# A change to a kernel

A Trainium2 kernel in raw Bass. Each change is traced through the code before it is run; then its result is given, and at the end why.

## The inputs

From the reference program:

~~~python
kernel_name = 'mk_early_fusion_embed_d2_tok_img768_r4_6aa579'
~~~

The reference program's inputs, by name, type and shape:

~~~text
x: float32 [4, 3, 64, 64]
x_txt: int32 [4, 77]
mask_BS_i0_1: int32 [4, 77]
L0_tok_W0: float32 [64, 48]
L0_tok_b0: float32 [64]
L0_tok_W1: float32 [64, 192]
L0_tok_b1: float32 [64]
L0_tok_W2: float32 [64, 768]
L0_tok_b2: float32 [64]
L0_tok_Wf: float32 [192, 192]
L0_tok_bf: float32 [192]
L0_tok_idx0: int32 [4096]
L0_tok_idx1: int32 [1024]
L0_tok_idx2: int32 [256]
L0_txt_word_emb: float32 [30522, 192]
L0_txt_pos_emb3: float32 [3, 192]
L0_txt_type_emb: float32 [2, 192]
L0_txt_emb_ln_g: float32 [192]
L0_txt_emb_ln_b: float32 [192]
L0_txt_Wq: float32 [2, 192, 192]
L0_txt_bq: float32 [2, 192]
L0_txt_Wk: float32 [2, 192, 192]
L0_txt_bk: float32 [2, 192]
L0_txt_Wv: float32 [2, 192, 192]
L0_txt_bv: float32 [2, 192]
L0_txt_Wo: float32 [2, 192, 192]
L0_txt_bo: float32 [2, 192]
L0_txt_ln1_g: float32 [2, 192]
L0_txt_ln1_b: float32 [2, 192]
L0_txt_W1: float32 [2, 192, 768]
L0_txt_b1: float32 [2, 768]
L0_txt_W2: float32 [2, 768, 192]
L0_txt_b2: float32 [2, 192]
L0_txt_ln2_g: float32 [2, 192]
L0_txt_ln2_b: float32 [2, 192]
L0_txt_Wg: float32 [192, 192]
L0_txt_bg: float32 [192]
L0_txt_pos_emb2: float32 [128, 192]
L0_txt_type_emb2: float32 [2, 192]
L0_txt_norm_g: float32 [192]
L0_txt_norm_b: float32 [192]
L0_attn_Wq: float32 [192, 192]
L0_attn_bq: float32 [192]
L0_attn_Wk: float32 [192, 192]
L0_attn_bk: float32 [192]
L0_attn_Wv: float32 [192, 192]
L0_attn_bv: float32 [192]
L0_attn_Wo: float32 [192, 192]
L0_attn_bo: float32 [192]
L0_ffn_gate_weight: float32 [16, 192]
L0_ffn_Wg: float32 [16, 768, 192]
L0_ffn_Wu: float32 [16, 768, 192]
L0_ffn_Wd: float32 [16, 192, 768]
L0_ffn_Ws_g: float32 [384, 192]
L0_ffn_Ws_u: float32 [384, 192]
L0_ffn_Ws_d: float32 [192, 384]
L1_attn_mu: float32 [12, 192]
L1_attn_val_w: float32 [192, 192]
L1_attn_val_b: float32 [192]
L1_attn_w1: float32 [192, 768]
L1_attn_b1: float32 [768]
L1_attn_w2: float32 [768, 192]
L1_attn_b2: float32 [192]
L1_attn_ln_g: float32 [192]
L1_attn_ln_b: float32 [192]
L1_ffn_Wg: float32 [192, 8]
L1_ffn_W1: float32 [8, 192, 768]
L1_ffn_b1: float32 [8, 768]
L1_ffn_W2: float32 [8, 768, 192]
L1_ffn_b2: float32 [8, 192]
~~~

## The kernel

This version passes the check below. Parts that the changes do not touch are left out, as marked.

~~~python
from contextlib import ExitStack, contextmanager
import concourse.bass as bass
from concourse import mybir
ALU = mybir.AluOpType
ACT = mybir.ActivationFunctionType
AX = mybir.AxisListType
F32 = mybir.dt.float32
I32 = mybir.dt.int32
U32 = mybir.dt.uint32
I8 = mybir.dt.int8
BF16 = mybir.dt.bfloat16
B = 4
IMG_TOK = 256
TXT_TOK = 77
SEQ = IMG_TOK + TXT_TOK
N = B * SEQ
D = 192
# ... lines 18 to 25 left out
DH = D // HEADS
# ... lines 27 to 44 left out
XD = 256
WG, WU, WB, WD = 0, FF, 2 * FF, 3 * FF
# ... lines 47 to 51 left out
SLOTB = 128
NSB = (N + E1 * (SLOTB - 1)) // SLOTB
# ... lines 54 to 65 left out
        sb = lambda n, s, d=F32: ctx.enter_context(nc.sbuf_tensor(n, s, d))
# ... lines 67 to 76 left out
    def k(self, name, rows=128):
        o, n = KC[name]
        return self.konst[0:rows, o:o + n]
# ... lines 80 to 90 left out
def signals(nc, stage, *names, soft=()):
    with ExitStack() as s:
        sems = [s.enter_context(nc.semaphore(f"{stage}_{n}")) for n in names]
        yield sems
        with nc.Block() as block:
            @block.gpsimd
            def _(pool):
                for run in runs([x.num for n, x in zip(names, sems) if n in soft]):
# ... lines 99 to 101 left out
def bc(ap, n, at):
    shape = list(ap.shape)
    return ap.unsqueeze(at).to_broadcast(shape[:at] + [n] + shape[at:])
def layer_norm(m, name, src, dst, nblk, blk, eps, gamma=None, beta=None, background=None,
# ... lines 106 to 111 left out
    with signals(nc, name, "mean", "centred", "squared", "var", "std", "recip", "spread", "normed", "affine",
                 "loaded") as (mean, centred, squared, var, std, recip, spread, normed, affine, loaded):
        with nc.Block() as block:
            if loads:
                @block.sync
                def _(sp):
                    for to, source in loads:
                        sp.dma_start(to, source).then_inc(loaded, 16)
# ... lines 120 to 179 left out
            def _(dve):
# ... lines 181 to 185 left out
                def norm(j):
# ... lines 187 to 190 left out
                    nc.vector.tensor_tensor(out, m.cen[:, :, cols], bc(ps[0:Q, BANKS + j % BANKS, 0:blk], C, 1),
                                            ALU.mult).then_inc(normed, 1)
# ... lines 193 to 212 left out
class Patches:
    GATHERS = 2 * 16 + 8 + 2
    def __init__(self, m, ctx, loaded, gathered):
        sb = lambda n, s, d=F32: ctx.enter_context(m.nc.sbuf_tensor(n, s, d))
# ... lines 217 to 224 left out
    def gather(self, pool, upto):
        pool.wait_ge(self.loaded, 16)
        for k in range(self.done, upto):
            src, dst = self.targets[k]
            pool.indirect_dma_start(dst, None, self.m.d[src],
                                    bass.IndirectOffsetOnAxis(ap=self.idx[:, k:k + 1], axis=0))\
                .then_inc(self.gathered, 16)
        self.done = upto
# ... lines 233 to 236 left out
        sb = lambda n, s, d=F32: ctx.enter_context(nc.sbuf_tensor(n, s, d))
# ... lines 238 to 354 left out
    before = SLOTS[:SLOTS.index((kind, i))]
# ... lines 356 to 358 left out
        sb = lambda n, s, d=F32: ctx.enter_context(m.nc.sbuf_tensor(n, s, d))
# ... lines 360 to 373 left out
        self.add = sb("txt_add", [Q + 1, 4, D])
# ... lines 375 to 390 left out
def text_stage(m, patches, xs, s_fill):
    nc, ps = m.nc, m.ps
    with ExitStack() as ctx:
# ... lines 394 to 399 left out
        with signals(nc, "txt", "ids", "const", "pos", "wa0", "vecs", "wm0", "wl1", "last", "rows0", "rows1", "rows2",
# ... lines 401 to 404 left out
                     soft=("rows0", "rows1", "rows2", "types")) as (
# ... lines 406 to 411 left out
            with nc.Block() as block:
                @block.sync
                def _(sp):
# ... lines 415 to 447 left out
                    for k in range(5):
                        sp.dma_start(fill[:, 19 * k:19 * (k + 1), :], bc(zeros[:, :], 19, 1)).then_inc(s_fill, 16)
                @block.gpsimd
                def _(pool):
# ... lines 452 to 455 left out
                    for g in range(WTILES):
                        for r in range(3):
                            pool.indirect_dma_start(v.e[:, g * 3 + r, :], None, m.d["word_emb"],
                                                    bass.IndirectOffsetOnAxis(ap=v.tri[:, r * 3 + g:r * 3 + g + 1],
                                                                              axis=0)).then_inc(s_rows[g], 16)
# ... lines 461 to 465 left out
                    for b in range(B):
                        pool.indirect_dma_start(v.aux[:, b, :], None, m.d["type2"],
                                                bass.IndirectOffsetOnAxis(ap=v.tt[:, b:b + 1], axis=0))\
# ... lines 469 to 472 left out
                    for r in (0, 2):
                        pool.tensor_tensor(v.keep[:, r, :], v.keep[:, r, :], v.keep[:, 1, :], ALU.mult)\
                            .then_inc(s_set, 1)
                    pool.wait_ge(s_ty, 16 * B)
                    pool.tensor_tensor(v.aux[:, :, :], v.aux[:, :, :], bc(v.pos2[:, :], B, 1), ALU.add)\
                        .then_inc(s_set, 1)
                    patches.gather(pool, Patches.GATHERS)
                    pool.wait_ge(s_set, 5)
                    for g in range(WTILES):
# ... lines 482 to 485 left out
                        for c in range(C):
                            pool.tensor_tensor(v.kept[:, c, :, :],
                                               x[0:Q, c, at(i):at(i) + GT].rearrange("p (r n) -> p r n", r=3),
                                               v.keep[:, :, g * WT:(g + 1) * WT], ALU.mult).then_inc(s_kept, 1)
# ... lines 490 to 637 left out
                def _(act):
                    def std(sem, k, kind, n, rows, done):
                        act.wait_ge(sem, k)
                        nc.scalar.activation(v.rs[0:rows, kind, 0:n], v.mv[0:rows, kind, 0:n, 1], ACT.Sqrt, bias=eps)\
# ... lines 642 to 724 left out
                def _(dve):
                    n = [0]
                    def link(ins):
                        n[0] += 1
                        ins.then_inc(s_v, 1)
                        dve.wait_ge(s_v, n[0])
                    def stats(kind, parts, done):
# ... lines 732 to 735 left out
                        for r in range(len(parts)):
                            ins = nc.vector.bn_aggr(v.mv[0:rows, kind, r, :], v.st[0:rows, r, :])
                        ins.then_inc(done, 1)
                    def norm(kind, parts, to, std, k, done):
                        rows = parts[0].shape[0]
                        rs = v.rs[0:rows, kind, 0:len(parts)]
                        dve.wait_ge(std, k)
                        link(nc.vector.reciprocal(rs, rs))
                        for r, part in enumerate(parts):
                            ins = nc.vector.tensor_scalar(to[r], part, v.mv[0:rows, kind, r, 0:1], rs[:, r:r + 1],
                                                          ALU.subtract, ALU.mult)
                        ins.then_inc(done, 1)
                    def scores(i):
# ... lines 749 to 752 left out
                        for q in range(3):
                            ins = nc.vector.tensor_tensor(v.prod[:, q, :, :], bc(v.qkv[:, g, q, 0:D], 3, 1),
                                                          v.qkv[:, g, :, D:2 * D], ALU.mult)
# ... lines 756 to 760 left out
                        for k in range(3):
                            ins = nc.vector.tensor_scalar(s[:, :, k, :], s[:, :, k, :], DH ** -0.5,
                                                          v.kbias[:, k * 3 + g:k * 3 + g + 1], ALU.mult, ALU.add)
                        link(ins)
                        link(nc.vector.tensor_reduce(v.red[:, :, :], s.rearrange("p q k h -> p q h k"), AX.X, ALU.max))
                        nc.vector.tensor_tensor(s, s, bc(v.red[:, :, :], 3, 2), ALU.subtract).then_inc(s_sc, 1)
                    def values(i):
# ... lines 768 to 772 left out
                        link(nc.vector.tensor_tensor(s, s, bc(v.red[:, :, :], 3, 2), ALU.mult))
                        for q in range(3):
                            ins = nc.vector.tensor_tensor(
                                v.prod[:, q, :, :].rearrange("p k (h d) -> p k h d", d=DH), bc(s[:, q, :, :], DH, 3),
                                v.qkv[:, g, :, 2 * D:3 * D].rearrange("p k (h d) -> p k h d", d=DH), ALU.mult)
# ... lines 778 to 787 left out
                    link(nc.vector.tensor_scalar(v.kbias[:, :], v.kbias[:, :], -1.0, 10000.0, ALU.add, ALU.mult))
                    nc.vector.memset(v.kbias[:, 3:6], 0.0)
                    dve.wait_ge(s_pos, 32)
                    link(nc.vector.tensor_tensor(v.pos3[:, :, :], v.pos3[:, :, :], bc(v.type0[:, :], 3, 1), ALU.add))
# ... lines 792 to 809 left out
                    for i in range(GL):
# ... lines 811 to 819 left out
                        if i >= 3:
# ... lines 821 to 825 left out
                            for c in range(C):
                                nc.vector.tensor_tensor(v.gx[:, :, c, 1 + g * WT:1 + (g + 1) * WT], v.kept[:, c, :, :],
                                                        m.cen[:, c, 0:GT].rearrange("p (r n) -> p r n", r=3), ALU.mult)\
# ... lines 829 to 836 left out
HQ = 4
# ... lines 838 to 841 left out
def attention0(m):
    nc, ps = m.nc, m.ps
    xq = m.cen
    with ExitStack() as ctx:
        sb = lambda n, s, d=F32: ctx.enter_context(nc.sbuf_tensor(n, s, d))
# ... lines 847 to 853 left out
        x8 = sb("a0_x8", [Q, C, N], I8)
# ... lines 855 to 896 left out
        with signals(nc, "a0", "max", "all", "scale", "set", "bo", "bias", "quant", "xq", "proj", "qk", "value", "ve",
# ... lines 898 to 909 left out
            with nc.Block() as block:
                @block.gpsimd
                def _(pool):
# ... lines 913 to 916 left out
                    pool.partition_all_reduce(scale[:, 0:1], scale[:, 1:2], Q, bass.bass_isa.ReduceOp.max)\
# ... lines 918 to 1065 left out
                def _(dve):
                    def quantise(b):
                        cols = slice(b * SEQ, (b + 1) * SEQ)
                        nc.vector.tensor_scalar(x8[:, :, cols], m.x[0:Q, :, cols], scale[:, 1:2], None, ALU.mult)\
                            .then_inc(s_q8, 1)
                        dve.wait_ge(s_q8, b + 1)
                        nc.vector.tensor_scalar(xq[:, :, cols], x8[:, :, cols], scale[:, 0:1], None, ALU.mult)\
# ... lines 1073 to 1079 left out
                    nc.vector.tensor_scalar(scale[:, 0:1], scale[:, 0:1], 1.0 / 127.0, 1e-8, ALU.mult, ALU.max)\
# ... lines 1081 to 1085 left out
                    for s in sorted(fill):
# ... lines 1087 to 1098 left out
                        for u in fill[s]:
# ... lines 1100 to 1104 left out
                            elif u[0] == "turn":
# ... lines 1106 to 1115 left out
                                to = cr[:, b % 2, :, ch * HQ * DH:(ch + 1) * HQ * DH]
                                nc.vector.tensor_tensor(to.rearrange("p t (h d) -> p t h d", d=DH), t4[:, :, :, 0:DH],
                                                        bc(rd[:, :, :], DH, 3), ALU.mult).then_inc(s_nm, 1)
# ... lines 1119 to 1126 left out
def pick_tokens(m, x_rows, y_rows, ids, vals, wgu, wd, gw, early_weights, zr):
    nc, ps = m.nc, m.ps
    with ExitStack() as ctx:
        sb = lambda n, s, d=F32: ctx.enter_context(nc.sbuf_tensor(n, s, d))
# ... lines 1131 to 1138 left out
        xr = sb("pk_xr", [RT, TILES, XD])
# ... lines 1140 to 1142 left out
        with signals(nc, "pk", "score", "sig", "turned", "rows", "zero", "stored", "gu", "silu", "up", "hid",
                     "down", "downc", "round", "order", "best", "topf") as (
                s_sc, s_sg, s_tn, s_r, s_z, s_st, s_gu, s_si, s_up, s_h, s_d, s_dc, s_v, s_o, s_b, s_tf):
            with nc.Block() as block:
# ... lines 1147 to 1215 left out
                def _(act):
# ... lines 1217 to 1225 left out
                    for t in range(TILES):
                        act.wait_ge(s_tn, t + 1)
                        nc.scalar.copy(xr[:, t, 0:D], ps[0:RT, 4 + t % 2, 0:D])
                        nc.scalar.copy(xr[:, t, D:XD], ps[0:RT, 4 + t % 2, 128:D]).then_inc(s_r, 1)
# ... lines 1230 to 1243 left out
                def _(pool):
                    pool.memset(zr[:, :, :], 0.0).then_inc(s_z, 1)
                    for u in range(NBLK * FSC):
# ... lines 1247 to 1251 left out
                        nc.gpsimd.tensor_tensor(g[:, j % 2, f, :], sg[:, u % 2, :], su[:, u % 2, :], ALU.mult)\
# ... lines 1253 to 1256 left out
                def _(dve):
                    n = [0]
                    def link(ins):
                        n[0] += 1
                        ins.then_inc(s_v, 1)
                        dve.wait_ge(s_v, n[0])
# ... lines 1263 to 1279 left out
                    for k, (_, _, at, to) in enumerate(PLACES):
                        r, slot = slice(at, to), min(k, 1)
# ... lines 1282 to 1285 left out
                        link(nc.vector.scalar_tensor_tensor(step[r, k, :], number2, float(HALF), number,
                                                            ALU.add, ALU.subtract))
                        link(nc.vector.tensor_tensor(step[r, k, :], step[r, k, :], less[r, k, :], ALU.mult))
                        if k < 2:
                            nc.vector.tensor_tensor(ids[r, k, :], step[r, k, :], number, ALU.add)
def run_experts(m, x_rows, y_rows, ids, vals, w, s_wu, s_wd, yr, s_yl):
# ... lines 1292 to 1294 left out
    with ExitStack() as ctx:
        sb = lambda n, s, d=F32: ctx.enter_context(nc.sbuf_tensor(n, s, d))
        xg = sb("ex_xg", [128, 4, 2, XD])
# ... lines 1298 to 1305 left out
        with signals(nc, "ex", "gath0", "gath1", "gath2", "gath3", "turned", "xt", "up", "silu", "hid", "main", "tail",
                     "out", "scat0", "scat1", soft=("gath0", "gath1", "gath2", "gath3", "scat0", "scat1")) as (
# ... lines 1308 to 1315 left out
            with nc.Block() as block:
# ... lines 1317 to 1328 left out
                def _(pool):
                    def gather(e):
                        if e >= 4:
                            pool.wait_ge(s_tn, e - 3)
                        for k, r in enumerate((first, tail)):
                            pool.indirect_dma_start(xg[r, e % 4, k, :], None, x_rows,
                                                    bass.IndirectOffsetOnAxis(ap=ids[r, k, e:e + 1], axis=0))\
                                .then_inc(s_g[e % 4], 16)
                    def scatter(e):
                        if e >= 2:
                            pool.wait_ge(s_sc[e % 2], 32 * (e // 2))
                        for k, r, src in ((0, first, yo[:, e % 4, :]), (1, tail, yt[rest(e), e // 2 % 2, :])):
                            pool.indirect_dma_start(y_rows[e % 2],
                                                    bass.IndirectOffsetOnAxis(ap=ids[r, k, e:e + 1], axis=0),
                                                    src, None, compute_op=ALU.add).then_inc(s_sc[e % 2], 16)
                    for e in range(4):
                        gather(e)
                    for e in range(0, E0, 2):
                        for n in (e + 4, e + 5):
                            if n < E0:
                                gather(n)
# ... lines 1350 to 1355 left out
                def _(pe):
                    def turn(e):
# ... lines 1358 to 1360 left out
                        for k, r in enumerate((first, tail)):
                            n, at = r.stop - r.start, k * 128
                            nc.tensor.transpose(ps[:, TURNED, at:at + n], xg[r, e % 4, k, 0:128], m.konst[r, r])
                            last = nc.tensor.transpose(ps[:, TURNED, CAP + at:CAP + at + n],
                                                       xg[r, e % 4, k, 128:XD], m.konst[r, r])
# ... lines 1366 to 1429 left out
                def _(dve):
# ... lines 1431 to 1436 left out
                    def product(e):
                        if e >= 3:
                            dve.wait_ge(s_dt, (e - 3) // 2 + 1)
                        for fc in range(2):
                            dve.wait_ge(s_si, 2 * e + fc + 1)
                            nc.vector.tensor_tensor(hid[:, e % 3, 3 * fc:3 * fc + 3, :], sg[:, fc, :, :],
                                                    ps[:, UP[2 + fc], 0:3 * CAP].rearrange("p (f n) -> p f n", f=3),
                                                    ALU.mult).then_inc(s_h, 1)
                    def out(e):
# ... lines 1446 to 1448 left out
                        nc.vector.tensor_scalar(yo[:, e % 4, :], ps[:, MAIN[e % 2], 0:D], vals[:, 0, e:e + 1],
                                                None, ALU.mult).then_inc(s_o, 1)
                    def out_tails(e):
                        dve.wait_ge(s_dt, (e + 1) // 2)
                        for x in (e - 1, e):
# ... lines 1454 to 1456 left out
                            nc.vector.tensor_scalar(yt[r, x // 2 % 2, :], ps[r, TAIL, 0:D], vals[r, 1, x:x + 1],
                                                    None, ALU.mult).then_inc(s_o, 1)
# ... lines 1459 to 1469 left out
def experts_pick(m, yr, s_yl):
    nc = m.nc
    x_rows = nc.dram_tensor("x_rows", (N, XD), F32, kind="Internal").ap()
    y_rows = [nc.dram_tensor(f"y_rows{i}", (N, D), F32, kind="Internal").ap() for i in range(2)]
# ... lines 1474 to 1494 left out
            run_experts(m, x_rows, y_rows, ids, vals, w, s_wu, s_wd, yr, s_yl)
SLOTROWS = 11 * SLOTB
XS_ROWS = (E1 - 1) * SLOTROWS + NSB * SLOTB
XE = XD + 4
EB2 = FF + FF // 2 + FC
EW1 = EB2 + D
EW2 = FC * D
# ... lines 1502 to 1507 stand in the diff
        chain, late, last = i < B, 0 <= i - 1 < B, 0 <= i - 3 < B
        units = ([("rows", i, 2)] * chain + [("up", (i - 1, f + 3 * k), 1) for f in range(3) for k in range(2)] * late
                 + ([("dist", (i, t), 1) for t in range(ST)] + [("val", i, 2)]) * chain
                 + [("logit", i - 3, 1)] * last + ([("exps", i, 1), ("sum", i, 2)]) * chain
                 + [("rank", i - 3, 1)] * last)
        for kind, key, size in units:
            if order % 4 + size > 4:
                order += 4 - order % 4
            at[kind, key] = order
# ... lines 1517 to 1520 left out
class Second:
    def __init__(self, m, ctx, yr):
        sb = lambda n, s, d=F32: ctx.enter_context(m.nc.sbuf_tensor(n, s, d))
# ... lines 1524 to 1532 left out
        self.hh = sb("l1_hh", [RT, ST, XD])
# ... lines 1534 to 1557 left out
        self.cmp = sb("l1_cmp", [1, NSB, E1])
        self.own = sb("l1_own", [1, NSB])
        self.base = sb("l1_base", [1, NSB])
        self.wat = sb("l1_wat", [1, NSB], I32)
        self.rowat = sb("l1_rowat", [1, NSB], I32)
        self.w1at = sb("l1_w1at", [1, NSB], I32)
        self.zero = sb("l1_zero", [128, D])
        self.bw = sb("l1_bw", [128, WDEEP, EW1])
# ... lines 1566 to 1571 stand in the diff
        self.xc = m.sq[0:Q, :, 0:SEQ]
        self.bh = m.h_all[:, :, :].rearrange("p c n -> p (c n)")[:, 0:2 * FF].rearrange("p (u f n) -> p u f n", u=2, f=FC)
def second_layer(m, yr, s_yl, s_fill, xs, out):
    nc, ps = m.nc, m.ps
    with ExitStack() as ctx:
        v = Second(m, ctx, yr)
        we = ctx.enter_context(nc.sbuf_tensor("l1_we", [128, E1 * EW2], F32))
        seq = lambda b: slice(b * SEQ, (b + 1) * SEQ)
        tile = lambda b, t: slice(b * SEQ + t * RT, b * SEQ + (t + 1) * RT)
        bank = lambda kind, key: 4 + SECOND[kind, key] % 4
        pair = lambda b, w: ps[0:RT, b:b + 2, :].rearrange("p a f -> p (a f)")[:, 0:ST * 256]\
            .rearrange("p (t f) -> p t f", t=ST)[:, :, 0:w]
        spot = lambda b, t: (b + t // 2, t % 2 * 256)
        with signals(nc, "l1", "cw", "cm", "we", "once", "rows", "ysum", "hrows", "var1", "std1", "norm1", "turn1", "x", "mcopy", "mu", "max", "e12",
                     "dist", "p", "val", "ve", "exps", "ecopy", "sum", "mult", "hh", "res", "turn2", "y", "up", "gelu",
# ... lines 1587 to 1601 stand in the diff
                def _(sp):
                    sp.dma_start(v.wv[0:Q, :, :], m.d["a1_wv"][0:Q, :, :]).then_inc(s_cw, 16)
                    sp.dma_start(v.wv[Q:Q + 1, :, :], m.d["a1_wv"][Q:Q + 1, :, :]).then_inc(s_cw, 16)
                    sp.dma_start(v.w1[:, :], m.d["a1_w1"]).then_inc(s_cm, 16)
                    sp.dma_start(v.b1[:, :], m.d["a1_b1"]).then_inc(s_cm, 16)
                    sp.dma_start(v.w2[:, :, :], m.d["a1_w2"]).then_inc(s_cm, 16)
                    sp.dma_start(v.gb[:, :, :], m.d["a1_gb"].rearrange("o (k d) -> o k d", k=3)
# ... lines 1609 to 1615 stand in the diff
                            .then_inc(s_we, 16)
                    rows_out = out[0:N, :].rearrange("(t p) d -> p t d", p=RT)
                    for b in range(B):
                        sp.wait_ge(s_hn, b + 1)
                        sp.dma_start(rows_out[:, ST * b:ST * (b + 1), :], v.ht[:, ST * b:ST * (b + 1), :])\
                            .then_inc(s_ba, 16)
                    def load_weights(u):
                        if u >= WDEEP:
                            sp.wait_ge(s_by, u - WDEEP + 1)
                        own = sp.value_load(v.w1at[0:1, u:u + 1], min_val=0, max_val=(E1 - 1) * 128)
                        sp.dma_start(v.bw[:, u % WDEEP, :], m.d["e1_w1"][bass.ds(own, 128), :])\
                            .then_inc(s_bw[u % WDEEP], 16)
                    def load_rows(u):
                        if u >= XDEEP:
                            sp.wait_ge(s_by, u - XDEEP + 1)
                        rowat = sp.value_load(v.rowat[0:1, u:u + 1], min_val=0, max_val=XS_ROWS - SLOTB)
                        sp.dma_start(v.bx[:, u % XDEEP, :], xs[bass.ds(rowat, SLOTB), :]).then_inc(s_br[u % XDEEP], 16)
# ... lines 1633 to 1637 left out
                    for u in range(1, NSB):
# ... lines 1639 to 1641 left out
                        if u + 2 < NSB:
                            load_rows(u + 2)
                @block.gpsimd
                def _(pool):
                    rows = lambda b: slice(ST * b, ST * (b + 1))
                    pool.memset(v.zero[:, :], 0.0).then_inc(s_on, 1)
                    pool.memset(v.xr[:, :, XD:XE], 0.0).then_inc(s_on, 1)
                    pool.wait_ge(s_on, 2)
                    pool.tensor_copy(v.xr[:, :, XD + 1], m.k("tok", RT)).then_inc(s_on, 1)
                    for i in range(ROUNDS):
                        k, q = i - 2, i - 3
                        if i < B:
# ... lines 1654 to 1656 left out
                            pool.tensor_tensor(v.ht[:, rows(i), :], v.ht[:, rows(i), :], bc(v.gb[:, 1, :], ST, 1), ALU.add)\
                                .then_inc(s_hb, 1)
                        if 0 <= k < GAMMAS:
                            pool.wait_ge(s_n2, k + 1)
                            pool.tensor_tensor(v.n2[:, :, :], v.n2[:, :, :], bc(v.gb[:, 0, :], ST, 1), ALU.mult)\
# ... lines 1662 to 1666 left out
                        if i < B:
# ... lines 1668 to 1670 left out
                            pool.tensor_tensor(v.res[:, i % 2, :, :], v.hh[:, :, 0:D], bc(v.gb[:, 2, :], ST, 1), ALU.add)\
                                .then_inc(s_re, 1)
                        if 0 <= q < B:
                            if q == 0:
                                pool.wait_ge(s_fill, 80)
                                pool.wait_ge(s_on, 3)
                            pool.wait_ge(s_n3, q + 1)
                            pool.tensor_copy(v.xr[:, rows(q), D:XD], v.xr[:, rows(q), 128:D]).then_inc(s_tw, 1)
                            pool.wait_ge(s_tw, q + 1)
                            pool.wait_ge(s_sl, q + 1)
                            for t in range(ST * q, ST * (q + 1)):
                                pool.indirect_dma_start(xs, bass.IndirectOffsetOnAxis(ap=v.slots[:, t:t + 1], axis=0),
# ... lines 1683 to 1694 stand in the diff
                def _(pe):
                    held = {}
                    turned = []
                    def hold(kind, key, size, *freed):
                        at = SECOND[kind, key]
                        for a in range(at, at + size):
                            b = next((b for b in range(a - 4, -1, -4) if b in held), None)
                            for f in held[b] if b is not None else ():
# ... lines 1703 to 1726 left out
                            nc.tensor.matmul(ps[:, bank("up", (j, u)), 0:SEQ], v.w1[:, u * 128:(u + 1) * 128],
                                             v.xh[:, j % 2, 0, :], start=True, stop=False)
                        for k in range(2):
                            r = slice(64 * k, 64 * k + 64)
                            nc.tensor.matmul(ps[:, bank("up", (j, f + 3 * k)), 0:SEQ], v.w1[r, FF + f * 128:FF + (f + 1) * 128],
                                             v.xh[r, j % 2, 1, :], start=False, stop=True).then_inc(s_u, 1)
# ... lines 1733 to 1853 left out
                    def columns(u):
                        pe.wait_ge(s_br[u % XDEEP], 16 * (u // XDEEP + 1))
                        if u >= 2:
                            pe.wait_ge(s_bx, u - 1)
                        x, b = v.bx[:, u % XDEEP, :], 7 * (u % 2)
                        nc.tensor.transpose(ps[:, b, 0:SLOTB], x[:, 0:128], m.ident(SLOTB))
                        nc.tensor.transpose(ps[:, b, SLOTB:2 * SLOTB], x[:, 128:XD], m.ident(SLOTB)).then_inc(s_bt, 1)
                    def block_up(u):
# ... lines 1862 to 1864 left out
                        for fc in range(2):
                            if u >= 2:
                                pe.wait_ge(s_bs, 2 * (u - 2) + fc + 1)
                            for f in range(3):
                                at = (3 * fc + f) * 128
                                nc.tensor.matmul(ps[:, b + fc, f * SLOTB:(f + 1) * SLOTB], v.bw[:, u % WDEEP, at:at + 128],
                                                 v.bt[:, u % 2, 0, :], start=f == 0, stop=False, skip_group_check=True)
                        for f in range(3):
                            for fc in range(2):
                                r, at = slice(64 * fc, 64 * fc + 64), FF + f * 128
                                last = nc.tensor.matmul(ps[:, b + fc, f * SLOTB:(f + 1) * SLOTB],
                                                        v.bw[r, u % WDEEP, at:at + 128], v.bt[r, u % 2, 1, :],
                                                        start=False, stop=f == 2, skip_group_check=True)
                                if f == 2:
                                    last.then_inc(s_bu, 1)
                    def block_down(u):
                        wat = pe.value_load(v.wat[0:1, u:u + 1], min_val=0, max_val=(E1 - 1) * EW2)
                        if u >= 2:
                            pe.wait_ge(s_by, u - 1)
                        for f in range(FC):
                            if f % 3 == 0:
                                pe.wait_ge(s_bs, 2 * u + f // 3 + 1)
                            last = nc.tensor.matmul(ps[:, BD + u % 2, 0:D], v.bh[:, u % 2, f, :],
                                                    we[:, bass.ds(wat + f * D, D)], start=f == 0, stop=f == FC - 1)
                        last.then_inc(s_bd, 1)
# ... lines 1890 to 1894 left out
                    for u in range(NSB):
                        if u + 1 < NSB:
                            block_up(u + 1)
                        if u + 2 < NSB:
# ... lines 1899 to 1901 left out
                def _(act):
                    def std(sem, n, kind, eps, done):
                        act.wait_ge(sem, n)
                        nc.scalar.activation(v.rs[:, kind, :], v.mv[:, kind, :, 1], ACT.Sqrt, bias=eps).then_inc(done, 1)
# ... lines 1906 to 1973 left out
                    for u in range(NSB):
                        for fc in range(2):
                            act.wait_ge(s_bu, 2 * u + fc + 1)
                            if u >= 2 and fc == 0:
                                act.wait_ge(s_bd, u - 1)
                            for f in range(3 * fc, 3 * fc + 3):
                                at = FF + FF // 2 + f
                                last = nc.scalar.activation(v.bh[:, u % 2, f, :],
                                                            ps[:, 1 + 2 * (u % 2) + fc, f % 3 * SLOTB:(f % 3 + 1) * SLOTB],
                                                            ACT.Silu, bias=v.bw[:, u % WDEEP, at:at + 1])
                            last.then_inc(s_bs, 1)
                @block.vector
                def _(dve):
                    n = [0]
                    def link(ins):
                        n[0] += 1
                        ins.then_inc(s_lk, 1)
                        dve.wait_ge(s_lk, n[0])
                    def stats(kind, parts, done):
                        for t, part in enumerate(parts):
                            ins = nc.vector.bn_stats(v.st[:, kind, t, :], part)
                        link(ins)
                        for t in range(ST):
                            ins = nc.vector.bn_aggr(v.mv[:, kind, t, :], v.st[:, kind, t, :])
                        ins.then_inc(done, 1)
                    def norm(kind, parts, to, std, k, done):
                        dve.wait_ge(std, k)
                        link(nc.vector.reciprocal(v.rs[:, kind, :], v.rs[:, kind, :]))
                        for t, part in enumerate(parts):
                            ins = nc.vector.tensor_scalar(to[t], part, v.mv[:, kind, t, 0:1], v.rs[:, kind, t:t + 1],
                                                          ALU.subtract, ALU.mult)
# ... lines 2005 to 2016 left out
                    for i in range(ROUNDS):
                        j, k, q = i - 1, i - 2, i - 3
                        chain, late, end = i < B, 0 <= j < B, 0 <= q < B
                        if chain:
# ... lines 2021 to 2024 left out
                            for at, to in two:
                                dve.wait_ge(s_h, 2 * i + to - 1)
                                part = v.ht[:, ST * i + at:ST * i + to, :]
                                nc.vector.tensor_tensor(part, part, pair(bank("rows", i), D)[:, at:to, :], ALU.add)\
# ... lines 2029 to 2037 left out
                            link(nc.vector.tensor_tensor(v.kc[:, 1, :], var, rs, ALU.mult))
                            link(nc.vector.scalar_tensor_tensor(v.kc[:, 0, :], v.kc[:, 1, :], -1.0, rs, ALU.mult, ALU.mult))
                            nc.vector.tensor_scalar(xn4[:, :, 0, Q], v.kc[:, 0, :], D / 2.0, None, ALU.mult)
                            for t in range(ST):
                                ins = nc.vector.tensor_scalar(xn4[:, t, :, 0:Q], halves(rows[t]), v.mv[:, 0, t, 0:1],
                                                              rs[:, t:t + 1], ALU.subtract, ALU.mult)
# ... lines 2044 to 2046 left out
                        if GAMMAS <= k < B:
                            mine = v.ht[:, ST * k:ST * (k + 1), :]
                            dve.wait_ge(s_n2, k + 1)
                            link(nc.vector.tensor_tensor(v.n2[:, :, :], v.n2[:, :, :], bc(v.gb[:, 0, :], ST, 1), ALU.mult))
                            dve.wait_ge(s_hb, k + 1)
                            nc.vector.tensor_tensor(mine, mine, v.n2[:, :, :], ALU.add).then_inc(s_hn, 1)
                        if chain:
# ... lines 2054 to 2059 left out
                            nc.vector.tensor_scalar(v.nmx[:, 0:1], v.nmx[:, 0:1], -2.0 / D, None, ALU.mult).then_inc(s_mx, 1)
# ... lines 2061 to 2063 left out
                        if end:
# ... lines 2065 to 2071 left out
                            nc.vector.tensor_tensor(v.sh[:, :, :], lg, bc(v.red[:, :], E1, 2), ALU.subtract).then_inc(s_sh, 1)
                        if chain:
                            dve.wait_ge(s_v, i + 1)
                            dve.wait_ge(s_ec, i + 1)
                            nc.vector.tensor_tensor(v.ve[:, :, 0:D].rearrange("p t (h d) -> p t h d", d=DH),
                                                    pair(bank("val", i), D).rearrange("p t (h d) -> p t h d", d=DH),
                                                    bc(v.ve[:, :, D:D + HEADS], DH, 3), ALU.mult).then_inc(s_ve, 1)
                        if end:
# ... lines 2080 to 2082 left out
                            link(nc.vector.tensor_scalar(v.lt[:, :, :], v.sh[:, :, :], 0.0, -float(E1), ALU.is_equal, ALU.mult))
                            link(nc.vector.tensor_tensor(v.lt[:, :, :], v.lt[:, :, :], iota, ALU.add))
                            link(nc.vector.tensor_reduce(v.red[:, :], v.lt[:, :, :], AX.X, ALU.min))
                            link(nc.vector.tensor_tensor(v.one[:, tiles, :], v.lt[:, :, :], bc(v.red[:, :], E1, 2),
# ... lines 2087 to 2093 left out
                            nc.vector.reciprocal(v.xr[:, tiles, XD], v.red[:, :]).then_inc(s_oh, 1)
                        if chain:
# ... lines 2096 to 2104 left out
                            nc.vector.tensor_tensor(hh.rearrange("p t (h d) -> p t h d", d=DH),
                                                    sums[:, :, 0:D].rearrange("p t (h d) -> p t h d", d=DH),
                                                    bc(v.rd[:, :, :], DH, 3), ALU.mult).then_inc(s_nm, 1)
                            dve.wait_ge(s_nm, i + 1)
                            link(nc.vector.tensor_tensor(v.hh[:, :, D:XD], v.hh[:, :, 128:D], xn4[:, :, 1, 128 - Q:Q], ALU.add))
# ... lines 2110 to 2115 left out
                        if end:
                            dve.wait_ge(s_r, q + 1)
                            rank = ps[0:RT, bank("rank", q), 0:ST * E1].rearrange("p (t e) -> p t e", t=ST)
                            base = m.k("base8", RT).rearrange("p (t e) -> p t e", t=ST)
                            link(nc.vector.tensor_tensor(v.lt[:, :, :], rank, base, ALU.add))
                            link(nc.vector.tensor_tensor(v.lt[:, :, :], v.lt[:, :, :], v.one[:, tiles, :], ALU.mult))
                            link(nc.vector.tensor_reduce(v.red[:, :], v.lt[:, :, :], AX.X, ALU.add))
                            nc.vector.tensor_copy(v.slots[:, tiles], v.red[:, :]).then_inc(s_sl, 1)
                        if late:
# ... lines 2125 to 2128 left out
                            for at, to in two:
                                nc.vector.tensor_tensor(v.n2[:, at:to, :], v.res[:, j % 2, at:to, :],
                                                        ps[0:RT, 0:2, :].rearrange("p a f -> p (a f)")[:, 0:ST * 256]
                                                        .rearrange("p (t f) -> p t f", t=ST)[:, at:to, 0:D], ALU.add)\
# ... lines 2133 to 2138 left out
                    link(nc.vector.tensor_scalar(v.cnt[:, :], ps[0:RT, bank("count", 0), 0:E1], float(SLOTB - 1), None,
# ... lines 2140 to 2147 left out
                    first = bc(v.first[0:1, 0:E1], NSB, 1)
# ... lines 2149 to 2151 left out
                    link(nc.vector.tensor_tensor(v.cmp[:, :, :], v.cmp[:, :, :], first, ALU.mult))
                    link(nc.vector.tensor_reduce(v.base[:, :], v.cmp[:, :, :], AX.X, ALU.max))
                    link(nc.vector.tensor_tensor(v.base[:, :], blk[:, :, 0], v.base[:, :], ALU.subtract))
                    link(nc.vector.tensor_scalar(v.base[:, :], v.base[:, :], float(SLOTB), None, ALU.mult))
                    link(nc.vector.scalar_tensor_tensor(v.base[:, :], v.own[:, :], float(SLOTROWS), v.base[:, :],
                                                        ALU.mult, ALU.add))
                    link(nc.vector.tensor_copy(v.rowat[:, :], v.base[:, :]))
                    link(nc.vector.tensor_scalar(v.w1at[:, :], v.own[:, :], 128.0, None, ALU.mult))
                    nc.vector.tensor_scalar(v.wat[:, :], v.own[:, :], float(EW2), None, ALU.mult).then_inc(s_at, 1)
                    def columns(u):
                        tok = v.bx[:, u % XDEEP, XD + 1:XD + 2]
                        dve.wait_ge(s_bt, u + 1)
                        if u >= 2:
                            dve.wait_ge(s_bu, 2 * (u - 1))
                        if u >= XDEEP:
                            dve.wait_ge(s_bst[(u - XDEEP) % 4], 16 * ((u - XDEEP) // 4 + 1))
# ... lines 2168 to 2184 stand in the diff
                        if u + 2 < NSB:
                            columns(u + 2)
                        rows_done(u)
def program(nc, dram, out):
    with ExitStack() as ctx:
        m = Machine(nc, ctx, dram)
        xs = nc.dram_tensor("slot_x", (XS_ROWS, XE), F32, kind="Internal").ap()
        with signals(nc, "ahead", "filled", *[f"rows{b}" for b in range(B)]) as (s_fill, *s_yl):
            with signals(nc, "patches", "loaded", "gathered", soft=("gathered",)) as (loaded, gathered):
# ... lines 2194 to 2216 left out
def constants():
# ... lines 2218 to 2226 left out
    put("tok", (np.arange(TILES) * RT + np.arange(RT)[:, None] - N).astype(np.float32))
    put("row", np.arange(128, dtype=np.float32).reshape(128, 1))
    put("blk", np.tile(np.repeat(np.arange(NSB, dtype=np.float32), E1), (128, 1)))
# ... lines 2230 to 2322 left out
    a["e1_w1"] = np.concatenate([w1[:, :128], tails, b1, b2], 2).reshape(E1 * 128, EW1)
    a["e1_w2"] = i["L1_ffn_W2"].reshape(E1, FC, 128, D).transpose(0, 2, 1, 3).reshape(E1 * 128, EW2)
    return {k: ac(x) for k, x in a.items()}
def kernel(**inputs):
    import numpy as np
    import concourse.bacc as bacc
    from concourse.bass_utils import run_bass_kernel_spmd as run
    arrays = layout({k: np.asarray(v) for k, v in inputs.items()})
# ... lines 2331 to 2337 stand in the diff
~~~

## The check

Each version is built for the chip and then run in the instruction-level simulator with its race detector on. The run must end, and the outputs must be finite and agree with the reference within bounds. A version can fail by a data race, a semaphore race, a deadlock, NaN or inf, wrong values, a read of memory that it has not written, or a refusal by the build. The simulator fills memory that was never written with NaN and refuses most reads of bytes that still belong to an earlier tile.

## Change 1, to the kernel above

~~~diff
--- before.py
+++ after.py
@@ -1502,6 +1502,8 @@
 WDEEP, XDEEP = 4, 6
 ROUNDS = B + 3
 GAMMAS = 2
+SPARE = 8
+OUT_ROWS = N + SPARE * SLOTB
 def second_slots():
     at, order = {}, 0
     for i in range(ROUNDS):
@@ -1566,6 +1568,7 @@
         self.bx = sb("l1_bx", [128, XDEEP, XE])
         self.bt = sb("l1_bt", [128, 2, C, SLOTB])
         self.by = sb("l1_by", [128, 4, D])
+        self.bh1 = sb("l1_bh", [128, 4, D])
         self.odd = sb("l1_odd", [128, 2])
         self.to = sb("l1_to", [128, XDEEP], I32)
         self.hid = m.cen_all[:, :, :].rearrange("p c n -> p (c n)")[:, 0:FC * SEQ].rearrange("p (f n) -> p f n", f=FC)
@@ -1587,15 +1590,18 @@
                      "down", "dsum", "var2", "std2", "norm2", "beta", "gamma", "h", "var3", "std3", "norm3", "turn3", "xc",
                      "logit", "shift", "ex", "onehot", "rank", "slots", "placed", "count", "where", "link",
                      "brow0", "brow1", "brow2", "brow3", "brow4", "brow5", "bw0", "bw1", "bw2", "bw3", "bturn", "bx",
-                     "bup", "bsilu", "bdown", "bout", "twice", "base", "badd0", "badd1", "badd2", "badd3",
-                     soft=("placed", "badd0", "badd1", "badd2", "badd3")) as (
+                     "bup", "bsilu", "bdown", "bout", "twice", "base", "bput0", "bput1", "bput2", "bput3",
+                     "token", "own0", "own1", "own2", "own3",
+                     soft=("placed", "bput0", "bput1", "bput2", "bput3", "own0", "own1", "own2", "own3")) as (
                 s_cw, s_cm, s_we, s_on, s_h, s_ya, s_hc, s_var1, s_std1, s_n1, s_x, s_xf, s_mc, s_mu, s_mx, s_e,
                 s_d, s_p, s_v, s_ve, s_et, s_ec, s_nu, s_nm, s_hh, s_re, s_y, s_yf, s_u, s_g,
                 s_w, s_ds, s_var2, s_std2, s_n2, s_hb, s_gm, s_hn, s_var3, s_std3, s_n3, s_z, s_zf,
                 s_l, s_sh, s_ex, s_oh, s_r, s_sl, s_pl, s_cnt, s_at, s_lk,
                 s_b0, s_b1, s_b2, s_b3, s_b4, s_b5, s_bw0, s_bw1, s_bw2, s_bw3, s_bt, s_bx,
-                s_bu, s_bs, s_bd, s_by, s_tw, s_ba, s_bst0, s_bst1, s_bst2, s_bst3):
+                s_bu, s_bs, s_bd, s_by, s_tw, s_ba, s_bst0, s_bst1, s_bst2, s_bst3,
+                s_to, s_bg0, s_bg1, s_bg2, s_bg3):
             s_bst = (s_bst0, s_bst1, s_bst2, s_bst3)
+            s_bg = (s_bg0, s_bg1, s_bg2, s_bg3)
             s_br, s_bw = (s_b0, s_b1, s_b2, s_b3, s_b4, s_b5), (s_bw0, s_bw1, s_bw2, s_bw3)
             with nc.Block() as block:
                 @block.sync
@@ -1609,7 +1615,8 @@
                                  .to_broadcast([RT, 3, D])).then_inc(s_cm, 16)
                     sp.dma_start(v.wg[:, :, :], m.d["e1_gate"]).then_inc(s_cm, 16)
                     sp.wait_ge(s_on, 1)
-                    sp.dma_start(out[N:N + 128, :], v.zero[:, :]).then_inc(s_ba, 16)
+                    sp.dma_start(out[N:OUT_ROWS, :].rearrange("(k p) d -> p k d", p=128), bc(v.zero[:, :], SPARE, 1))\
+                        .then_inc(s_ba, 16)
                     sp.wait_ge(s_hh, 1)
                     for e in range(E1):
                         sp.dma_start(we[:, e * EW2:(e + 1) * EW2], m.d["e1_w2"][e * 128:(e + 1) * 128, :])\
@@ -1683,12 +1690,21 @@
                                                         v.xr[:, t, :], None).then_inc(s_pl, 16)
                     pool.wait_ge(s_pl, 16 * TILES)
                     pool.wait_ge(s_ba, 16 * (B + 1))
+                    def gather(u):
+                        pool.wait_ge(s_to, u + 1)
+                        if u >= 4:
+                            pool.wait_ge(s_by, u - 3)
+                        pool.indirect_dma_start(v.bh1[:, u % 4, :], None, out,
+                                                bass.IndirectOffsetOnAxis(ap=v.to[:, u % XDEEP:u % XDEEP + 1], axis=0))\
+                            .then_inc(s_bg[u % 4], 16)
+                    gather(0)
+                    gather(1)
                     for u in range(NSB):
+                        if u + 2 < NSB:
+                            gather(u + 2)
                         pool.wait_ge(s_by, u + 1)
-                        if u:
-                            pool.wait_ge(s_bst[(u - 1) % 4], 16 * ((u - 1) // 4 + 1))
                         pool.indirect_dma_start(out, bass.IndirectOffsetOnAxis(ap=v.to[:, u % XDEEP:u % XDEEP + 1], axis=0),
-                                                v.by[:, u % 4, :], None, compute_op=ALU.add).then_inc(s_bst[u % 4], 16)
+                                                v.by[:, u % 4, :], None).then_inc(s_bst[u % 4], 16)
                     for u in range(NSB - 4, NSB):
                         pool.wait_ge(s_bst[u % 4], 16 * (u // 4 + 1))
                 @block.tensor
@@ -2168,17 +2184,20 @@
                         nc.vector.tensor_copy(v.bt[:, u % 2, :, :], ps[:, 7 * (u % 2), 0:C * SLOTB]
                                               .rearrange("p (c n) -> p c n", c=C)).then_inc(s_bx, 1)
                         link(nc.vector.tensor_scalar(v.odd[:, u % 2:u % 2 + 1], tok, 0.0, None, ALU.is_equal))
-                        link(nc.vector.tensor_tensor(v.odd[:, u % 2:u % 2 + 1], v.odd[:, u % 2:u % 2 + 1], m.k("row"), ALU.mult))
-                        link(nc.vector.scalar_tensor_tensor(v.to[:, u % XDEEP:u % XDEEP + 1], tok, float(N),
-                                                            v.odd[:, u % 2:u % 2 + 1], ALU.add, ALU.add))
+                        link(nc.vector.scalar_tensor_tensor(v.odd[:, u % 2:u % 2 + 1], m.k("row"), float(u % SPARE * SLOTB),
+                                                            v.odd[:, u % 2:u % 2 + 1], ALU.add, ALU.mult))
+                        nc.vector.scalar_tensor_tensor(v.to[:, u % XDEEP:u % XDEEP + 1], tok, float(N),
+                                                       v.odd[:, u % 2:u % 2 + 1], ALU.add, ALU.add).then_inc(s_to, 1)
+                        dve.wait_ge(s_to, u + 1)
                     def rows_done(u):
                         dve.wait_ge(s_bd, u + 1)
                         if u >= 4:
                             dve.wait_ge(s_bst[u % 4], 16 * (u // 4))
                         link(nc.vector.tensor_tensor(v.by[:, u % 4, :], ps[:, 5 + u % 2, 0:D],
                                                      v.bw[:, u % WDEEP, EB2:EW1], ALU.add))
-                        nc.vector.tensor_scalar(v.by[:, u % 4, :], v.by[:, u % 4, :], v.bx[:, u % XDEEP, XD:XD + 1], None,
-                                                ALU.mult).then_inc(s_by, 1)
+                        dve.wait_ge(s_bg[u % 4], 16 * (u // 4 + 1))
+                        nc.vector.scalar_tensor_tensor(v.by[:, u % 4, :], v.by[:, u % 4, :], v.bx[:, u % XDEEP, XD:XD + 1],
+                                                       v.bh1[:, u % 4, :], ALU.mult, ALU.add).then_inc(s_by, 1)
                     columns(0)
                     columns(1)
                     for u in range(NSB):
@@ -2331,7 +2350,7 @@
     nc = bacc.Bacc("TRN2", target_bir_lowering=False, num_devices=1)
     dram = {k: nc.dram_tensor(f"in_{k}", v.shape, mybir.dt.from_np(v.dtype), kind="ExternalInput").ap()
             for k, v in arrays.items()}
-    out = nc.dram_tensor("out", (N + 128, D), F32, kind="ExternalOutput").ap()
+    out = nc.dram_tensor("out", (OUT_ROWS, D), F32, kind="ExternalOutput").ap()
     program(nc, dram, out)
     r = run(nc, [{f"in_{k}": v for k, v in arrays.items()}], core_ids=[0])
     return r.results[0]["out"][:N].reshape(B, SEQ, D)
~~~

### Trace

1. The diff, hunk by hunk.
 - Constants: `SPARE = 8`, `OUT_ROWS = N + SPARE * SLOTB`, which is 1332 + 1024 = 2356.
 - `Second`: new SBUF tensor `bh1`, named "l1_bh", [128, 4, 192] fp32.
 - Signals: "badd*" renamed "bput*"; new "token" and "own0..3", with the latter soft; unpacked as `s_to` and `s_bg0..3`.
 - sync: the zero store now covers `out[N:OUT_ROWS]`.
 - gpsimd: `gather(u)` reads `out` into `bh1[u % 4]`; the scatter loses `compute_op=ALU.add` and the wait on the previous scatter.
 - vector: spare index arithmetic, `s_to`, a wait on `s_bg`, and a fused multiply-add into `v.by`.
 - `kernel`: `out` has `OUT_ROWS` rows.

2. Names against targets. The printed groups hold 16, 14, 13, 10, 12 and 10 semaphores, 75 in all, and five more make 80. The new names come last, in the order token, own0 to own3, as do `s_to, s_bg0..3`. The stage stays below the 256 semaphores on the core, of which some are reserved. The SWDGE-raised own semaphores are soft, like "gath0".."gath3".

3. Space. `bh1` costs 4*192*4 = 3072 bytes per partition. The total cannot be formed because many allocations are left out. The printed `v.bh` is a view of `m.h_all`, so no printed tensor already carries the name "l1_bh".

4. Sizes. `fill` gets 5*19 = 95 blocks of 128 rows if it spans all of xs, 12160 rows. `XS_ROWS = (E1 - 1)*1408 + NSB*128` equals 12160 with E1 = 8 and NSB = (1332 + 1016)//128 = 18. The block loop runs u = 0..17.

5. Zero store. The destination is 1024 rows seen as [128, 8, 192]; `bc(v.zero, 8, 1)` is also [128, 8, 192]. `v.zero` is memset before `s_on` reaches 1. The store raises `s_ba` by 16 and the B stores of `ht` raise it by 64. Pool waits for 80 before `gather(0)`, so every row of `out` has been written before the first gather.

6. Index arithmetic. `odd = (tok == 0)`, then `(row + u%8*128) * odd`, then `to = tok + N + odd`. A real token has tok = token - 1332, which is negative, so odd is 0 and `to` is the token. An empty slot gives 1332 + 128*(u%8) + row. For u = 0 that is 1332..1459; for u = 7 it is 2228..2355; for u = 17 it is 1460..1587. The largest, 2355, is inside 2356 rows. The values are exact in fp32. Operands are [128, 1] in SBUF with an immediate, which is legal on VectorE.

7. Does the lost `link` leave the index unsafe? The final instruction raises `s_to`, and `dve.wait_ge(s_to, u + 1)` follows. The next write of `odd[u%2]`, two blocks later, is behind that wait. Gather(u) waits for `s_to >= u+1`, and put(u) comes later on the same engine, so both see completed indices.

8. Reuse of `to`, six slots. columns(6) rewrites slot 0 after `s_bst[0] >= 16`, so put(0) is finished. Put(0) was issued only after `s_by >= 1`, and rows_done(0) had waited for gather(0). Both readers are closed. At u = 17 the wait is `s_bst[3] >= 16*((11)//4+1) = 48`, and put(11) is the third on that semaphore.

9. Can a semaphore count come from two DMAs in flight? The Trainium skill warns that two in-flight DMAs on one semaphore can reach a threshold early. Put(4) needs `s_by >= 5`; rows_done(4) first waits for `s_bst[0] >= 16`, so put(0) is done. Likewise put(16) follows `s_bst[0] >= 64`, put(12) done. For the gathers, gather(4) needs `s_by >= 1`, which is after rows_done(0) waited for `s_bg[0] >= 16`. Gather(17) needs `s_by >= 14`, after rows_done(13) waited for `s_bg[1] >= 64`. Each semaphore has one DMA in flight.

10. `bh1` and `by` slots. Gather(u) overwrites `bh1[u % 4]` after rows_done(u-4) has completed its read. rows_done(u) writes `by[u % 4]` only after put(u-4) has completed, for example u = 10 waits for `s_bst[2] >= 32`, puts 2 and 6. The fused instruction reads `by` after the `link` and reads `bh1` after `s_bg`: at u = 0, 16; at u = 17, 80. Both are closed before any read.

11. With the serial wait removed, can accesses to `out` overlap without order? Each token is placed in one slot, so real rows of different blocks are disjoint and row-wise scatters do not meet. The question is the spare rows, shared by u and u+8. Gather(8) waits for `s_by >= 5`; rows_done(4) waited for `s_bst[0] >= 16`, which is put(0) complete. In general gather(u+8) follows rows_done(u+4), which follows put(u). Gather(17) needs `s_by >= 14`, and rows_done(13) waited for put(9), the block with the same spare rows. Put(u+8) is later still. Two blocks less than eight apart use different spare rows. Put(u) follows gather(u) through `s_bg` and `s_by`.

12. Would the checker take an indirect access as covering all of `out`? The unchanged placement issues three or more plain scatters to `xs` back to back with only `s_pl` increments, on distinct rows, so whole-tensor treatment would already collide there. That is evidence about write pairs; a gather beside a scatter rests on the same row treatment, and a small doubt stays.

13. Values. `(by * gate) + h` replaces a DMA addition of `by * gate` onto h. Each real row is written once, so a plain overwrite loses nothing. Empty rows carry gate 0 and h 0 and store 0 again. The gate scalar `bx[..., XD:XD+1]` is still held: load_rows(u+6) waits for `s_by >= u+1`, raised by this instruction.

14. Deadlock. First trips: gathers 0 and 1 need `s_to` 1 and 2 from columns(0) and columns(1), which need no put. Pool trip 0 issues gather(2) after columns(2); DVE does columns(2) before rows_done(0), and rows_done(0) needs gather(0), already issued. Trip 8: gather(10) needs `s_to >= 11` and `s_by >= 7`; columns(10) needs put(4), issued in trip 4, and `s_bu >= 18`, whose block_up(8) is issued before the PE reaches the later trips. Trips 16 and 17 issue no gather. The closing waits are 64 for slots 2 and 3, then 80 for slots 0 and 1, matching the put counts 4, 4, 5, 5.

15. Weighing. The riskiest new access is gather(u+8) of spare rows that put(u) wrote, closed by `dve.wait_ge(s_bst[u % 4], 16 * (u // 4))` in `rows_done` together with `pool.wait_ge(s_by, u - 3)`. The remaining doubts are the 3 KiB of unseen space and how gathers beside scatters are judged. No printed line yields a failure, so a pass is expected.

Verdict before the run: it passes the check (chance of passing: 84 in 100).

### Result

The version passed the check. It also gave the right result on a Trainium2 chip.

## Why change 1 passed

A near version failed with a data race:

~~~text
RaceCondition: Single-core race (core 0)
WRITE(out) without proper synchronization with prior op WRITE(out) that updates l1_bput1 to 16, but this WRITE only waited on l1_bput1 >= 0 since its last clear or decrement (8 increments before that are not counted). Both are SDMA packets (numbered per (queue, engine) ring, over the whole run, in the order their producers registered them): prior is packet #136 on SWDGE queue 0 (qPoolDynamic) engine 4; current is packet #140 on SWDGE queue 0 (qPoolDynamic) engine 4: same ring (engine 4), but no packet from #136 up to (not including) #140 carries DMB or WB, and a bit on the later packet itself  [cut]
[cut]
~~~

From that version to this one:

~~~diff
--- before.py
+++ after.py
@@ -1503,4 +1503,6 @@
 ROUNDS = B + 3
 GAMMAS = 2
+SPARE = 8
+OUT_ROWS = N + SPARE * SLOTB
 def second_slots():
     at, order = {}, 0
@@ -1614,5 +1616,6 @@
                     sp.dma_start(v.wg[:, :, :], m.d["e1_gate"]).then_inc(s_cm, 16)
                     sp.wait_ge(s_on, 1)
-                    sp.dma_start(out[N:N + 128, :], v.zero[:, :]).then_inc(s_ba, 16)
+                    sp.dma_start(out[N:OUT_ROWS, :].rearrange("(k p) d -> p k d", p=128), bc(v.zero[:, :], SPARE, 1))\
+                        .then_inc(s_ba, 16)
                     sp.wait_ge(s_hh, 1)
                     for e in range(E1):
@@ -2182,5 +2185,6 @@
                                               .rearrange("p (c n) -> p c n", c=C)).then_inc(s_bx, 1)
                         link(nc.vector.tensor_scalar(v.odd[:, u % 2:u % 2 + 1], tok, 0.0, None, ALU.is_equal))
-                        link(nc.vector.tensor_tensor(v.odd[:, u % 2:u % 2 + 1], v.odd[:, u % 2:u % 2 + 1], m.k("row"), ALU.mult))
+                        link(nc.vector.scalar_tensor_tensor(v.odd[:, u % 2:u % 2 + 1], m.k("row"), float(u % SPARE * SLOTB),
+                                                            v.odd[:, u % 2:u % 2 + 1], ALU.add, ALU.mult))
                         nc.vector.scalar_tensor_tensor(v.to[:, u % XDEEP:u % XDEEP + 1], tok, float(N),
                                                        v.odd[:, u % 2:u % 2 + 1], ALU.add, ALU.add).then_inc(s_to, 1)
@@ -2347,5 +2351,5 @@
     dram = {k: nc.dram_tensor(f"in_{k}", v.shape, mybir.dt.from_np(v.dtype), kind="ExternalInput").ap()
             for k, v in arrays.items()}
-    out = nc.dram_tensor("out", (N + 128, D), F32, kind="ExternalOutput").ap()
+    out = nc.dram_tensor("out", (OUT_ROWS, D), F32, kind="ExternalOutput").ap()
     program(nc, dram, out)
     r = run(nc, [{f"in_{k}": v for k, v in arrays.items()}], core_ids=[0])
~~~

The easiest place to break is `out` after the wait on the previous scatter went and `compute_op=ALU.add` was dropped. Real tokens are distinct, so their rows never meet, but empty slots need rows too. The line that keeps them apart is `float(u % SPARE * SLOTB)`: u = 0 gets rows 1332 to 1459, u = 1 gets 1460 to 1587, and the first repeat is u + 8. That repeat is ordered: `gather(u + 8)` waits for `s_by` at u + 5, and `rows_done(u + 4)` had waited on `s_bst` for put(u).

The near version used `m.k("row")` alone, so the empty slots of every block pointed into the same 128 rows from 1332. Its message names two writes of `out` on the Pool ring, the prior one raising `l1_bput1` to 16, which is put(1), and the current one having waited only for `l1_bput1 >= 0`. The current one is one of put(2), put(3) and put(4), since a put four later has waited for 16. The message says one ring gives these two writes no order without a barrier bit, and the DMA page of the Trainium skill agrees that placing both DMAs on the same queue is not a substitute for the completion semaphore.

Both colliding writes would likely carry zeros (gate 0, h 0), into rows that `[:N]` drops, so harm on a chip is doubtful; the near version there: not run.

The trace in hindsight. The forecast was right. Step 11 decided it: spare rows recur only eight blocks later, and the chain through `s_by` and `s_bst` puts the earlier scatter before the later gather. Recounted, u = 17 shares with u = 9, and `rows_done(13)` waits for 48, the third put on that semaphore. Step 3 rested on left-out allocations and step 12 on an inference about how the checker treats indirect rows. The result settles both doubts: the 3072 bytes fit, and gathers beside scatters of other rows are accepted. The near version's race fits step 12 as well, since it appears where empty slots share rows.

To carry over. When serialised accumulating scatters become overlapped gather, add and plain scatter, check the padding indices as well as the real ones: each row that two blocks in flight can share needs its own address or a completion wait between the two.
